# A change to a kernel

A Trainium2 kernel in raw Bass. Each change is traced through the code before it is run; then its result is given, and at the end why.

## The inputs

The reference program's inputs, by name, type and shape:

~~~text
x: float32 [16, 512, 128]
adj: int32 [16, 512, 512]
L0_gnn_W: float32 [128, 128]
L0_gnn_a: float32 [1, 256]
L1_gnn_W: float32 [128, 128]
L1_gnn_a: float32 [256, 1]
L2_gnn_W_w: float32 [128, 128]
L2_gnn_W_b: float32 [128]
L2_gnn_ai_w: float32 [1, 128]
L2_gnn_ai_b: float32 [1]
L2_gnn_aj_w: float32 [1, 128]
L2_gnn_aj_b: float32 [1]
L3_gnn_adj: float32 [1]
L3_gnn_weight: float32 [4, 128, 128]
L3_gnn_bias: float32 [128]
~~~

## The kernel

This version passes the check below. Parts that the changes do not touch are left out, as marked.

~~~python
from contextlib import ExitStack
import concourse.bass as bass
from concourse import mybir
F32 = mybir.dt.float32
BF16 = mybir.dt.bfloat16
I32 = mybir.dt.int32
ALU = mybir.AluOpType
ACT = mybir.ActivationFunctionType
AX = mybir.AxisListType
P = 128
G = 16
N = 512
D = 128
C = N // P
REL = 4
EPS = 1e-5
SLOPE = 0.2
FLOOR = 1e-30
TINY = 1e-37
LAYERS = 3
S1, S2 = 129, 130
FIRST, ALL_STEPS = -4, 2 + G * (LAYERS + 1)
LAST_ATTENTION, ATTENTION_END = G * LAYERS - 4, G * LAYERS + 3
R_EIGHTY, EXPONENT, BIAS, Z, RZ = range(5)
class Item:
    def __init__(self, l, g, r):
        self.l, self.g, self.r, self.b, self.m = l, g, r % 4, r % 2, g % 8
        self.done = g + (G * l + 1)
        self.of_layer = g + 1
def item(n):
    return Item(n // G, n % G, n % G) if n >= 0 else None
def build(nc, x, adj, adj_rows, w_in, w_out, a_in, b2, ab2, w3, b3, out):
    ctx = ExitStack()
    with ctx:
        def sb(name, shape, dt=F32):
            return ctx.enter_context(nc.sbuf_tensor(name, shape, dt))
        def pb(name, shape, dt=F32):
            return ctx.enter_context(nc.psum_tensor(name, shape, dt))
        sems = {}
        def sem(name):
            if name not in sems:
                sems[name] = ctx.enter_context(nc.semaphore(name))
            return sems[name]
        X = sb("X", [P, G, C, D])
        MT = sb("MT", [P, G, C, N], BF16)
# ... lines 46 to 49 left out
        empty_col = sb("empty_col", [P, G, C])
        x_cur = sb("x_cur", [P, C, D])
        xT = sb("xT", [P, 2, N])
        x_sum = sb("x_sum", [P, 2])
        hx = sb("hx", [P, 4, C, 132])
        h_mean = sb("h_mean", [P, 8, D])
        h_scaled = sb("h_scaled", [P, 2, C, 132])
        smax_own = sb("smax_own", [P, 2])
        smax = sb("smax", [P, 2])
        shifts = sb("shifts", [P, 2, 3])
        factors_raw = sb("factors_raw", [P, 2, 3, C])
        factors = sb("factors", [P, 2, 3, C])
        q_rows = sb("q_rows", [P, N])
        edge = sb("edge", [P, C, N])
        PT = sb("PT", [P, 2, C, N])
        col_tmp = sb("col_tmp", [P, 2, 5, C])
        col_full = sb("col_full", [P, G, C])
        residual = sb("residual", [P, 2, C, D])
        lin = residual
        mean_term = sb("mean_term", [P, 2, C, D])
        z_row = sb("z_row", [P, 2, C])
        rz_row = sb("rz_row", [P, 2, C])
        y = sb("y", [P, 2, C, D])
        elu_exp = sb("elu_exp", [P, C, D])
        stats = sb("stats", [P, C, 6])
        mean_var = sb("mean_var", [P, 2, C, 2])
        var_eps = sb("var_eps", [P, 2, C])
        rstd = sb("rstd", [P, 2, C])
# ... lines 78 to 84 left out
        col_sum = sb("col_sum", [P, 2, C])
# ... lines 86 to 95 left out
        bias2_hi = sb("bias2_hi", [P, 130], BF16)
        bias2_mid = sb("bias2_mid", [P, 130], BF16)
        bias2_rest = sb("bias2_rest", [P, 130])
        bias2_parts = sb("bias2_parts", [P, 130], BF16)
        rank_one = sb("rank_one", [P, 2, P], BF16)
        bias2_col = sb("bias2_col", [P, 1])
        bias3 = sb("bias3", [P, D])
        ab2_sb = sb("ab2_sb", [P, 2])
        shift_k = sb("shift_k", [P, 5])
        b2_a = sb("b2_a", [P, 2])
        floor_col = sb("floor_col", [P, 1])
        minus_full = sb("minus_full", [P, G, C])
        flag_int = sb("flag_int", [P, 1], I32)
        xT_ps = pb("xT_ps", [P, N])
        h_ps = pb("h_ps", [P, 2, 512])
        rows_ps = pb("rows_ps", [P, N])
        o_ps = [pb(f"o_ps{b}", [P, C, 256]) for b in range(2)]
        h_all_ps = h_ps[:, :, 0:260].rearrange("p k (c w) -> p k c w", c=2)
        smax_ps, h_mean_ps = h_ps[:, 0, 260:260 + P], h_ps[:, 1, 260:260 + D]
        def h_chunk_ps(c, width):
            return h_ps[:, c // 2, (c % 2) * 130:(c % 2) * 130 + width]
        sums_ps = (xT_ps, rows_ps)
        block = ctx.enter_context(nc.Block())
        def halves_of(chunks):
            return chunks.rearrange("p (k c) w -> p k c w", k=2)
        def pipeline(slot, begin, end, items):
            for n in range(begin, end):
                slot(lambda k, n=n: item(n + k) if n + k < items else None, n)
        def last_layers(attention_slot, relation_slot):
            def slot(at, n):
                if n < ATTENTION_END:
                    attention_slot(lambda k: at(k) if at(k) and at(k).l < LAYERS else None, n)
                relation_slot(lambda k: at(k) if at(k) and at(k).l == LAYERS else None, n)
            return slot
        def halves(it):
            return it.of_layer + (G if it.l == 2 else 0)
        def settle(eng):
            eng.wait_ge(sem("ready"), 1)
        def not_binary(eng):
            eng.wait_ge(sem("flag"), 1)
            return eng.value_load(flag_int[0:1, 0:1], min_val=0, max_val=1) > 0
        @block.sync
        def _(sp):
            def load_x(it):
                sp.dma_start(X[:, it.g, :, :], x[it.g, :, :, :]).then_inc(sem(f"x_in{it.g}"), 16)
# ... lines 141 to 156 left out
        W_IN, B_IN = 16 * 3, 16 * 3
        @block.gpsimd
        def _(pool):
# ... lines 160 to 167 left out
            def load_mask(it):
                pool.dma_start(MT[:, it.g, :, :], adj[it.g, :, :, :]).then_inc(sem(f"mask_in{it.g}"), 16)
            def mean(it):
                if it.l == 2:
                    if it.g >= 2:
                        pool.wait_ge(sem("y_lin"), it.of_layer - 2)
                elif it.g >= 2:
                    pool.wait_ge(sem("residual"), it.done - 2)
                pool.wait_ge(sem("h_mean"), halves(it))
                if it.l == 0:
                    pool.wait_ge(sem("empty_row"), it.of_layer)
                pool.tensor_tensor(mean_term[:, it.b, :, :],
                                   h_mean[:, it.m, :].unsqueeze(1).broadcast_to([P, C, D]),
                                   empty_row[:, it.g, :].unsqueeze(2).broadcast_to([P, C, D]),
                                   ALU.mult).then_inc(sem("mean_raw"), 1)
            def add_residual(it):
                if it.g >= 2:
                    pool.wait_ge(sem("y_sum"), it.done - 2)
                pool.wait_ge(sem(f"x_in{it.g}"), 16)
                pool.wait_ge(sem("mean_raw"), it.done)
                pool.tensor_tensor(residual[:, it.b, :, :], X[:, it.g, :, :], mean_term[:, it.b, :, :],
                                   ALU.add).then_inc(sem("residual"), 1)
            def scale_h(it):
                if it.l == 1:
                    pool.wait_ge(sem("rz_col"), it.of_layer)
                    by, first = col_tmp[:, it.b, RZ, :], 1
                else:
                    pool.wait_ge(sem("factors"), halves(it))
                    by, first = factors[:, it.b, 2, :], 0
                if it.l > 0 or it.g >= 2:
                    pool.wait_ge(sem("att"), it.done - 2)
                pool.tensor_tensor(h_scaled[:, it.b, :, first:1 + D], hx[:, it.r, :, first:1 + D],
                                   by.unsqueeze(2).broadcast_to([P, C, 1 + D - first]),
                                   ALU.mult).then_inc(sem("h_scaled"), 1)
            def find_rstd(it):
                pool.wait_ge(sem("mean_var"), it.done)
                pool.tensor_tensor(var_eps[:, it.b, :], mean_var[:, it.b, :, 1], eps_tile[:], ALU.add)\
                    .then_inc(sem("var_eps"), 1)
                pool.wait_ge(sem("var_eps"), it.done)
                pool.tensor_tensor(rstd[:, it.b, :], var_eps[:, it.b, :], neg_half[:], ALU.pow)\
                    .then_inc(sem("rstd"), 1)
            def find_offset(it):
                pool.tensor_tensor(neg_mean[:, it.b, :], mean_var[:, it.b, :, 0], minus_one[:], ALU.mult)\
                    .then_inc(sem("neg_mean"), 1)
                pool.wait_ge(sem("rstd"), it.done)
                pool.wait_ge(sem("neg_mean"), it.done)
                pool.tensor_tensor(offset[:, it.b, :], neg_mean[:, it.b, :], rstd[:, it.b, :], ALU.mult)\
                    .then_inc(sem("offset"), 1)
            def elu_low(it):
                pool.wait_ge(sem("elu_exp"), it.done - G)
                pool.tensor_tensor(elu_exp[:, :, :], elu_exp[:, :, :], X[:, it.g, :, :], ALU.add)\
                    .then_inc(sem("elu_low"), 1)
            def attention_slot(at, n):
                if at(8) and at(8).l == 0:
                    load_mask(at(8))
                if at(1) and at(1).l != 1:
                    scale_h(at(1))
                if at(-1) and at(-1).l == 1:
                    elu_low(at(-1))
                if at(-1) and at(-1).l == 0:
                    mean(at(-1))
                    add_residual(at(-1))
                if at(1) and at(1).l == 2:
                    mean(at(1))
                if at(-1) and at(-1).l == 2:
                    elu_low(at(-1))
                if at(-2):
                    find_rstd(at(-2))
                    find_offset(at(-2))
                if at(1) and at(1).l == 1:
                    scale_h(at(1))
            def relation_slot(at, n):
                if at(1):
                    it = at(1)
                    pool.wait_ge(sem("y_sum"), it.done - 2)
                    pool.wait_ge(sem("x_new"), it.done - G)
                    pool.tensor_tensor(residual[:, it.b, :, :], X[:, it.g, :, :],
                                       bias3[:, :].unsqueeze(1).broadcast_to([P, C, D]),
                                       ALU.add).then_inc(sem("residual"), 1)
                if at(-1):
                    find_rstd(at(-1))
                    find_offset(at(-1))
            def redo():
                with pool.Fori(0, G) as g:
                    for l in range(LAYERS):
# ... lines 253 to 265 left out
                        else:
                            pool.wait_ge(sem("re_terms"), k)
                            pool.tensor_tensor(h_scaled[:, 0, :, 0:1 + D], hx[:, 0, :, 0:1 + D],
                                               factors[:, 0, 2, :].unsqueeze(2).broadcast_to([P, C, 1 + D]),
                                               ALU.mult).then_inc(sem("re_scaled"), 1)
                            pool.wait_ge(sem("re_empty"), k_outer)
                            pool.tensor_tensor(mean_term[:, 0, :, :],
                                               h_mean[:, 0, :].unsqueeze(1).broadcast_to([P, C, D]),
                                               empty_row[:, 0, :].unsqueeze(2).broadcast_to([P, C, D]),
                                               ALU.mult).then_inc(sem("re_mean"), 1)
                        if l > 0:
                            settle(pool)
# ... lines 278 to 284 left out
                    pool.tensor_tensor(residual[:, 0, :, :], X[:, g, :, :],
                                       bias3[:, :].unsqueeze(1).broadcast_to([P, C, D]),
                                       ALU.add).then_inc(sem("re_residual"), 1)
                    redo_offset(g * (LAYERS + 1) + (LAYERS + 1))
            def redo_offset(k):
# ... lines 290 to 310 left out
        def _(pe):
# ... lines 312 to 318 left out
            def transpose_x(rows):
                for c in range(C):
                    last = pe.transpose(xT_ps[:, c * P:(c + 1) * P], rows[:, c, :], ident[:])
                return last
            def next_transpose(it):
                if it.l > 0 or it.g >= 1:
                    pe.wait_ge(sem("xT"), it.done - 1)
                if it.l == 0:
                    pe.wait_ge(sem(f"x_in{it.g}"), 16)
                else:
                    pe.wait_ge(sem("x_new"), it.done - G)
                transpose_x(X[:, it.g, :, :]).then_inc(sem("xT_ps"), 1)
# ... lines 331 to 344 left out
            def project(it):
                pe.wait_ge(sem("xT"), it.done)
                if it.l > 0 or it.g >= 1:
                    pe.wait_ge(sem("hx"), it.done - 1)
                    pe.wait_ge(sem("smax"), it.done - 1)
                if it.l == 2 and it.g == 0:
                    pe.wait_ge(sem("bias2_parts"), 1)
                last = project_layer(it.l, it.b)
                last.then_inc(sem("h_ps"), 1)
            def spread_max(it):
                pe.wait_ge(sem("smax_own"), it.done)
                pe.transpose(smax_ps, smax_own[:, it.b:it.b + 1].broadcast_to([P, P]), ident[:])\
                    .then_inc(sem("smax_ps"), 1)
            def spread_rows(it):
                if it.l == 1:
                    pe.wait_ge(sem("hx"), it.done)
                else:
                    pe.wait_ge(sem("factors"), halves(it))
                last = item(it.done - 2)
                if last and last.l == 1:
                    pe.wait_ge(sem("edge_lin"), last.of_layer * C)
                elif last:
                    pe.wait_ge(sem("PT"), last.done * C)
                for c in range(C):
                    col = hx[:, it.r, c, S1:S1 + 1] if it.l == 1 else factors[:, it.b, 0, c:c + 1]
                    last = pe.transpose(rows_ps[:, c * P:(c + 1) * P], col.broadcast_to([P, P]), ident[:])
                last.then_inc(sem("rows_ps"), 1)
            def attend(it):
                pe.wait_ge(sem("PT"), it.done * C)
                pe.wait_ge(sem("h_scaled"), it.done)
                if it.done > 2 and item(it.done - 3).l == 0:
                    pe.wait_ge(sem("y_sum"), it.done - 2)
                first = 1 if it.l == 1 else 0
                for ic in range(C):
                    for jc in range(C):
                        last = pe.matmul(o_ps[it.b][:, ic, first:1 + D], PT[:, it.b, jc, ic * P:(ic + 1) * P],
                                         h_scaled[:, it.b, jc, first:1 + D], start=(jc == 0), stop=(jc == C - 1))
                last.then_inc(sem("att"), 1)
            def attention_slot(at, n):
                if at(1):
                    spread_rows(at(1))
                if at(2):
                    spread_max(at(2))
                if n == G + 2:
                    pe.wait_ge(sem("flag_own"), 1)
                    pe.wait_ge(sem("xT"), at(3).done)
                    pe.transpose(xT_ps[:, 0:P], flag_own[:, 0:1].broadcast_to([P, P]), ident[:])\
                        .then_inc(sem("flag_ps"), 1)
                    pe.wait_ge(sem("flag_max"), 1)
                if at(4):
                    next_transpose(at(4))
                if at(3):
                    project(at(3))
                if n == -1:
                    pe.wait_ge(sem("b_in"), B_IN)
                    pe.matmul(o_ps[1][:, 0, 0:2], bias2_col[:, 0:1].broadcast_to([P, P]), a_cols[:, 2, :],
                              start=True, stop=True).then_inc(sem("b2_ps"), 1)
                if at(0):
                    attend(at(0))
            def gather(it):
                pe.wait_ge(sem("split"), it.of_layer)
                if it.g == 0:
                    pe.wait_ge(sem("xT"), G * LAYERS)
                elif it.g == 1:
                    pe.wait_ge(sem("PT"), G * LAYERS * C)
                else:
                    pe.wait_ge(sem("sum_taken"), it.of_layer - 2)
                for jc in range(C):
                    for part in range(3):
# ... lines 414 to 416 left out
            def project_sum(it):
                pe.wait_ge(sem("sum_taken"), it.of_layer)
                if it.g < 2:
                    pe.wait_ge(sem("y_lin"), G - 1 + it.g)
                else:
                    pe.wait_ge(sem("y_sum"), it.done - 2)
                for c in range(C):
                    last = pe.matmul(o_ps[it.b][:, c, 1:1 + D], xT[:, it.b, c * P:(c + 1) * P], w_rel[:, 0, :],
                                     start=True, stop=True)
                last.then_inc(sem("att"), 1)
            def relation_slot(at, n):
                if at(1):
                    gather(at(1))
                if at(0):
                    project_sum(at(0))
# ... lines 432 to 481 left out
        def _(act):
# ... lines 483 to 493 left out
            def take_xT(it):
                act.wait_ge(sem("xT_ps"), it.done)
                if it.l > 0 or it.g >= 2:
                    act.wait_ge(sem("h_ps"), it.done - 2)
                extra = dict(accum_out=x_sum[:, it.b:it.b + 1]) if it.l in (0, 2) else {}
                act.activation(xT[:, it.b, :], xT_ps[:], ACT.Copy, **extra).then_inc(sem("xT"), 1)
            def take_h(it):
                act.wait_ge(sem("h_ps"), it.done)
                if it.l in (0, 2):
                    if it.l > 0 or it.g >= 8:
                        act.wait_ge(sem("mean_raw"), halves(it) - 8)
                    act.activation(h_mean[:, it.m, :], h_mean_ps, ACT.Copy,
                                   scale=1.0 / N).then_inc(sem("h_mean"), 1)
                act.copy(halves_of(hx[:, it.r, :, 1:131]), h_all_ps).then_inc(sem("hx"), 1)
            def node_factors(it):
                act.wait_ge(sem("smax"), it.done)
                act.activation(shifts[:, it.b, :], shift_k[:, 0:3], ACT.Copy, scale=smax[:, it.b:it.b + 1])\
                    .then_inc(sem("shifts"), 1)
                act.wait_ge(sem("shifts"), it.done)
                if it.l > 0 or it.g >= 2:
                    act.wait_ge(sem("PT"), (it.done - 2) * C)
                    act.wait_ge(sem("h_scaled"), it.done - 2)
                raw = factors_raw[:, it.b, :, :]
                act.activation(raw[:, 0, :], hx[:, it.r, :, S1], ACT.Relu, scale=1 - SLOPE,
                               bias=shifts[:, it.b, 0:1])
                act.activation(raw[:, 1, :], hx[:, it.r, :, S2], ACT.Exp, scale=1 - SLOPE,
                               bias=shifts[:, it.b, 1:2])
                act.activation(raw[:, 2, :], hx[:, it.r, :, S2], ACT.Exp, scale=SLOPE,
                               bias=shifts[:, it.b, 2:3]).then_inc(sem("factors_raw"), 1)
                act.wait_ge(sem("factors_raw"), halves(it))
                act.activation(factors[:, it.b, 0, :], raw[:, 0, :], ACT.Exp, scale=-1.0)
                act.activation(factors[:, it.b, 1:3, :], raw[:, 1:3, :], ACT.Identity, bias=floor_col[:, 0:1])\
                    .then_inc(sem("factors"), 1)
            def column_exponents(it):
                act.wait_ge(sem("smax"), it.done)
                act.activation(shifts[:, it.b, 0:2], shift_k[:, 3:5], ACT.Copy, scale=smax[:, it.b:it.b + 1])\
                    .then_inc(sem("shifts"), 1)
                act.wait_ge(sem("shifts"), it.done)
                act.activation(col_tmp[:, it.b, EXPONENT, :], hx[:, it.r, :, S2], ACT.Relu, scale=1 - SLOPE,
                               bias=shifts[:, it.b, 0:1]).then_inc(sem("exponent"), 1)
            def take_rows(it):
                act.wait_ge(sem("rows_ps"), it.done)
                if it.g >= 1:
                    act.wait_ge(sem("edge_lin"), (it.of_layer - 1) * C)
                act.activation(q_rows[:, :], rows_ps[:], ACT.Copy, scale=SLOPE).then_inc(sem("rows_taken"), 1)
            def edges(it, cs):
                if cs[0] == 0:
                    act.wait_ge(sem("col_bias"), it.of_layer)
                for c in cs:
                    act.wait_ge(sem("edge_lin"), it.g * C + (c + 1))
                    act.activation(edge[:, c, :], edge[:, c, :], ACT.Exp, bias=col_tmp[:, it.b, BIAS, c:c + 1],
                                   scale=col_full[:, it.g, c:c + 1]).then_inc(sem("edge"), 1)
            def elu(it):
                if it.l > 1 or it.g >= 1:
                    act.wait_ge(sem("elu_exp"), it.done - (G + 1))
                if it.l == 1:
                    act.wait_ge(sem("att"), it.done)
                    lin_ps = o_ps[it.b][:, :, 1:1 + D]
                    act.activation(elu_low_arg[:, :, :], lin_ps, ACT.Relu, scale=-1.0)\
                        .then_inc(sem("elu_low_arg"), 1)
                else:
                    act.wait_ge(sem("y_lin"), it.of_layer)
                    act.activation(elu_low_arg[:, :, :], lin[:, it.b, :, :], ACT.Relu, scale=-1.0)\
                        .then_inc(sem("elu_low_arg"), 1)
                if it.done > G + 1:
                    act.wait_ge(sem("y_sum"), it.done - 1)
                act.wait_ge(sem("elu_low_arg"), it.done - G)
                act.activation(elu_exp[:, :, :], elu_low_arg[:, :, :], ACT.Exp, scale=-1.0)\
                    .then_inc(sem("elu_exp"), 1)
            def normalize(b, g, offset_sem, done, name):
                act.wait_ge(offset_sem, done)
                for c in range(C):
                    last = act.activation(X[:, g, c, :], y[:, b, c, :], ACT.Identity, bias=offset[:, b, c:c + 1],
                                          scale=rstd[:, b, c:c + 1])
                last.then_inc(sem(name), 1)
            def take_norm(it):
                normalize(it.b, it.g, sem("offset"), it.done, "x_new")
            def flag(it):
                act.wait_ge(sem(f"mask_in{it.g}"), 16)
                if it.g >= 1:
                    act.wait_ge(sem("flag_sum"), it.of_layer - 1)
                act.activation(square_out[:, :], MT[:, it.g, :, :].rearrange("p c i -> p (c i)"), ACT.Square,
                               bias=minus_half[:, 0:1], accum_out=flag_sum[:, it.g, :])\
                    .then_inc(sem("flag_sum"), 1)
            def attention_slot(at, n):
                if at(1) and at(1).l == 1:
                    take_rows(at(1))
                if at(-1) and at(-1).l == 1:
                    elu(at(-1))
                if at(1) and at(1).l == 1:
                    edges(at(1), (0, 1))
                if at(2) and at(2).l in (0, 2):
                    node_factors(at(2))
                if at(2) and at(2).l == 1:
                    column_exponents(at(2))
                if at(-1) and at(-1).l == 2:
                    elu(at(-1))
                if at(1) and at(1).l == 1:
                    edges(at(1), (2, 3))
                if at(-3) and at(-3).l != 1:
                    take_norm(at(-3))
                if at(-2) and at(-2).l == 1:
                    take_norm(at(-2))
                if at(3):
                    take_h(at(3))
                if at(4):
                    take_xT(at(4))
                if n == -1:
                    act.wait_ge(sem("b2_ps"), 1)
                    act.copy(b2_a[:, :], o_ps[1][:, 0, 0:2]).then_inc(sem("b2_a"), 1)
                if at(0) and at(0).l == 0:
                    flag(at(0))
            def relation_slot(at, n):
                if at(3):
                    it = at(3)
                    act.wait_ge(sem("split_rest"), it.of_layer)
                    act.copy(split[:, it.r, 1, :, :], rest[:, it.b, :, :]).then_inc(sem("split_mid"), 1)
                if at(4):
                    it = at(4)
                    act.wait_ge(sem("x_new"), it.done - G)
                    if it.g >= 4:
                        act.wait_ge(sem("sums"), it.of_layer - 4)
                    act.copy(split[:, it.r, 0, :, :], X[:, it.g, :, :]).then_inc(sem("split_hi"), 1)
                if at(1):
                    it = at(1)
                    act.wait_ge(sem("sums"), it.of_layer)
                    if it.g >= 2:
                        act.wait_ge(sem("att"), it.done - 2)
# ... lines 622 to 627 left out
            def redo():
                with act.Fori(0, G) as g:
                    for l in range(LAYERS):
# ... lines 631 to 635 left out
                        if l != 1:
                            act.activation(h_mean[:, 0, :], h_mean_ps, ACT.Copy,
                                           scale=1.0 / N).then_inc(sem("re_h_mean"), 1)
                        act.copy(halves_of(hx[:, 0, :, 1:131]), h_all_ps).then_inc(sem("re_hx"), 1)
                        act.wait_ge(sem("re_smax"), k)
                        k0 = 3 if l == 1 else 0
                        act.activation(shifts[:, 0, 0:3 if l != 1 else 2], shift_k[:, k0:5 if l == 1 else 3], ACT.Copy,
                                       scale=smax[:, 0:1]).then_inc(sem("re_shifts"), 1)
                        act.wait_ge(sem("re_shifts"), k)
                        if l == 1:
                            act.activation(col_tmp[:, 0, EXPONENT, :], hx[:, 0, :, S2], ACT.Relu, scale=1 - SLOPE,
                                           bias=shifts[:, 0, 0:1]).then_inc(sem("re_terms"), 1)
                            act.wait_ge(sem("re_rows"), k)
                            act.activation(q_rows[:, :], rows_ps[:], ACT.Copy, scale=SLOPE)\
                                .then_inc(sem("re_rows_taken"), 1)
                            for c in range(C):
                                act.wait_ge(sem("re_edge_lin"), g * C + (c + 1))
                                act.activation(edge[:, c, :], edge[:, c, :], ACT.Exp, bias=col_tmp[:, 0, BIAS, c:c + 1],
                                               scale=col_full[:, 0, c:c + 1]).then_inc(sem("re_edge"), 1)
                        else:
                            raw = factors_raw[:, 0, :, :]
# ... lines 657 to 660 left out
                            act.activation(raw[:, 2, :], hx[:, 0, :, S2], ACT.Exp, scale=SLOPE,
                                           bias=shifts[:, 0, 2:3]).then_inc(sem("re_raw"), 1)
                            act.wait_ge(sem("re_raw"), g * 2 + (1 if l == 0 else 2))
                            act.activation(factors[:, 0, 0, :], raw[:, 0, :], ACT.Exp, scale=-1.0)
                            act.activation(factors[:, 0, 1:3, :], raw[:, 1:3, :], ACT.Identity, bias=floor_col[:, 0:1])\
                                .then_inc(sem("re_terms"), 1)
                        if l > 0:
# ... lines 668 to 670 left out
                            else:
                                act.wait_ge(sem("re_lin"), g * 2 + 2)
                                high = lin[:, 0, :, :]
                            act.activation(elu_low_arg[:, :, :], high, ACT.Relu, scale=-1.0).then_inc(sem("re_elu_arg"), 1)
                            act.wait_ge(sem("re_elu_arg"), g * 2 + l)
                            act.activation(elu_exp[:, :, :], elu_low_arg[:, :, :], ACT.Exp, scale=-1.0)\
# ... lines 677 to 688 left out
            def redo_norm(g, k):
                settle(act)
                act.wait_ge(sem("re_offset"), k)
                for c in range(C):
                    last = act.activation(X[:, g, c, :], y[:, 0, c, :], ACT.Identity, bias=offset[:, 0, c:c + 1],
                                          scale=rstd[:, 0, c:c + 1])
                last.then_inc(sem("re_x"), 1)
# ... lines 696 to 701 left out
        def _(dve):
# ... lines 703 to 708 left out
            for f, value in enumerate((1 - SLOPE, SLOPE - 1, -SLOPE, 1 - SLOPE, SLOPE)):
                dve.memset(shift_k[:, f:f + 1], value)
            dve.memset(hx[:, :, :, 0:1], 1.0).then_inc(sem("ones"), 1)
            def split_bias2():
                dve.wait_ge(sem("b2_a"), 1)
                dve.tensor_tensor(bias2[:, D:D + 2], b2_a[:, :], ab2_sb[:, :], ALU.add).then_inc(sem("bias2"), 1)
                dve.wait_ge(sem("bias2"), 1)
                dve.tensor_copy(bias2_hi[:, :], bias2[:, :]).then_inc(sem("bias2"), 1)
                dve.wait_ge(sem("bias2"), 2)
                dve.tensor_copy(bias2_parts[0:1, :], bias2_hi[0:1, :])
                dve.tensor_tensor(bias2_rest[:, :], bias2[:, :], bias2_hi[:, :], ALU.subtract)\
                    .then_inc(sem("bias2"), 1)
                dve.wait_ge(sem("bias2"), 3)
                dve.tensor_copy(bias2_mid[:, :], bias2_rest[:, :]).then_inc(sem("bias2"), 1)
                dve.wait_ge(sem("bias2"), 4)
                dve.tensor_copy(bias2_parts[32:33, :], bias2_mid[32:33, :])
                dve.tensor_tensor(bias2_parts[64:65, :], bias2_rest[64:65, :], bias2_mid[64:65, :], ALU.subtract)\
                    .then_inc(sem("bias2_parts"), 1)
            def own_max(it):
                dve.wait_ge(sem("hx"), it.done)
                if it.l == 1:
                    dve.tensor_scalar(col_tmp[:, it.b, R_EIGHTY, :], hx[:, it.r, :, S2], 1 - SLOPE, None,
                                      ALU.mult).then_inc(sem("r_eighty"), 1)
                s = S1 if it.l == 1 else S2
                dve.tensor_reduce(smax_own[:, it.b:it.b + 1], hx[:, it.r, :, s], AX.X, ALU.max)\
                    .then_inc(sem("smax_own"), 1)
            def take_max(it):
                dve.wait_ge(sem("smax_ps"), it.done)
                dve.tensor_reduce(smax[:, it.b:it.b + 1], smax_ps, AX.X, ALU.max).then_inc(sem("smax"), 1)
            def column_terms(it):
                t = col_tmp[:, it.b, :, :]
                dve.wait_ge(sem("exponent"), it.of_layer)
                dve.scalar_tensor_tensor(out=t[:, BIAS, :], in0=t[:, EXPONENT, :], scalar=shifts[:, it.b, 1:2],
                                         in1=minus_full[:, it.g, :], op0=ALU.add, op1=ALU.mult)\
                    .then_inc(sem("col_bias"), 1)
                dve.wait_ge(sem("rows_taken"), it.of_layer)
                for c in range(C):
                    dve.scalar_tensor_tensor(out=edge[:, c, :], in0=rows_ps[:], scalar=t[:, R_EIGHTY, c:c + 1],
                                             in1=q_rows[:, :], op0=ALU.add, op1=ALU.max)\
                        .then_inc(sem("edge_lin"), 1)
            def weights(it, cs):
                if cs[0] == 0:
                    if it.l > 0 or it.g >= 2:
                        dve.wait_ge(sem("att"), it.done - 2)
                    if it.l != 1:
                        dve.wait_ge(sem("rows_ps"), it.done)
                    if it.l == 0:
                        dve.wait_ge(sem(f"mask_in{it.g}"), 16)
                for c in cs:
                    m = MT[:, it.g, c, :]
                    if it.l == 1:
                        dve.wait_ge(sem("edge"), it.g * C + (c + 1))
                        dve.scalar_tensor_tensor(out=PT[:, it.b, c, :], in0=m, scalar=empty_col[:, it.g, c:c + 1],
                                                 in1=edge[:, c, :], op0=ALU.max, op1=ALU.mult,
                                                 accum_out=col_tmp[:, it.b, Z, c:c + 1]).then_inc(sem("PT"), 1)
                    else:
                        extra = dict(accum_out=col_sum[:, it.b, c:c + 1]) if it.l == 0 else {}
                        dve.scalar_tensor_tensor(out=PT[:, it.b, c, :], in0=rows_ps[:],
                                                 scalar=factors[:, it.b, 1, c:c + 1], in1=m, op0=ALU.max,
                                                 op1=ALU.mult, **extra).then_inc(sem("PT"), 1)
            def find_empty_columns(it):
                dve.wait_ge(sem("PT"), it.done * C)
                dve.tensor_scalar(empty_col[:, it.g, :], col_sum[:, it.b, :], 0.0, None, ALU.is_equal)\
                    .then_inc(sem("empty_col"), 1)
            def column_sums(it):
                dve.wait_ge(sem("PT"), it.done * C)
                z = col_tmp[:, it.b, Z, :]
                dve.tensor_scalar(z, z, TINY, None, ALU.max).then_inc(sem("z_col"), 1)
            def column_factors(it):
                dve.wait_ge(sem("z_col"), it.of_layer)
                dve.reciprocal(col_tmp[:, it.b, RZ, :], col_tmp[:, it.b, Z, :]).then_inc(sem("rz_col"), 1)
            def row_sums(it):
                dve.wait_ge(sem("att"), it.done)
                if it.l == 0:
                    dve.tensor_scalar(empty_row[:, it.g, :], o_ps[it.b][:, :, 0], 0.0, None, ALU.is_equal)\
                        .then_inc(sem("empty_row"), 1)
                dve.tensor_scalar(z_row[:, it.b, :], o_ps[it.b][:, :, 0], TINY, None, ALU.max)\
                    .then_inc(sem("z_row"), 1)
            def row_factors(it):
                dve.wait_ge(sem("z_row"), halves(it))
                dve.reciprocal(rz_row[:, it.b, :], z_row[:, it.b, :]).then_inc(sem("rz_row"), 1)
            def take_out(it):
                o = o_ps[it.b]
                if it.l not in (0, 2):
                    dve.wait_ge(sem("att"), it.done)
                if it.l == 2:
                    dve.wait_ge(sem("y_sum"), it.done - 2)
                elif it.l > 0 or it.g >= 2:
                    dve.wait_ge(sem("x_new"), it.done - 2)
                if it.l in (0, 2):
                    dve.wait_ge(sem("rz_row"), halves(it))
                    if it.l == 0:
                        dve.wait_ge(sem("residual"), it.done)
                    else:
                        dve.wait_ge(sem("mean_raw"), halves(it))
                    add, to = (residual, y) if it.l == 0 else (mean_term, lin)
                    for c in range(C):
                        last = dve.scalar_tensor_tensor(out=to[:, it.b, c, :], in0=o[:, c, 1:1 + D],
                                                        scalar=rz_row[:, it.b, c:c + 1], in1=add[:, it.b, c, :],
                                                        op0=ALU.mult, op1=ALU.add)
                    last.then_inc(sem("y_sum" if it.l == 0 else "y_lin"), 1)
                else:
                    dve.wait_ge(sem("residual"), it.of_layer + G)
                    dve.tensor_tensor(y[:, it.b, :, :], o[:, :, 1:1 + D], residual[:, it.b, :, :],
                                      ALU.add).then_inc(sem("y_sum"), 1)
            def add_elu(it):
                dve.wait_ge(sem("elu_low"), it.done - G)
                dve.wait_ge(sem("x_new"), it.done - 2)
                high = o_ps[it.b][:, :, 1:1 + D] if it.l == 1 else lin[:, it.b, :, :]
                dve.scalar_tensor_tensor(out=y[:, it.b, :, :], in0=high, scalar=0.0,
                                         in1=elu_exp[:, :, :], op0=ALU.max, op1=ALU.add).then_inc(sem("y_sum"), 1)
            def moments(b, y_sem, stats_sem, done):
                dve.wait_ge(y_sem, done)
                for c in range(C):
                    last = dve.bn_stats(stats[:, c, :], y[:, b, c, :])
                last.then_inc(stats_sem, 1)
            def mean_and_variance(b, stats_sem, done, name):
                settle(dve)
                dve.wait_ge(stats_sem, done)
                for c in range(C):
                    last = dve.bn_aggr(mean_var[:, b, c, :], stats[:, c, :])
                last.then_inc(sem(name), 1)
            def finish(it):
                if it.l > 0 or it.g >= 1:
                    dve.wait_ge(sem("mean_var"), it.done - 1)
                moments(it.b, sem("y_sum"), sem("stats"), it.done)
            def aggregate(it):
                mean_and_variance(it.b, sem("stats"), it.done, "mean_var")
            def attention_slot(at, n):
                if n == G - 1:
                    dve.wait_ge(sem("empty_col"), G)
                    dve.tensor_scalar(minus_full[:, :, :], empty_col[:, :, :], -1.0, None, ALU.add)
                    dve.tensor_scalar(col_full[:, :, :], empty_col[:, :, :], -1.0, 1.0, ALU.mult, ALU.add)\
                        .then_inc(sem("col_full"), 1)
                    dve.wait_ge(sem("col_full"), 1)
                if n == 0:
                    split_bias2()
                if at(-1) and at(-1).l in (0, 2):
                    row_sums(at(-1))
                if at(2):
                    take_max(at(2))
                if at(-1) and at(-1).l in (0, 2):
                    row_factors(at(-1))
                if at(1) and at(1).l == 1:
                    column_terms(at(1))
                if at(-2) and at(-2).l == 0:
                    take_out(at(-2))
                if at(-1) and at(-1).l == 2:
                    take_out(at(-1))
                if at(-2) and at(-2).l == 2:
                    add_elu(at(-2))
                if at(-2) and at(-2).l != 1:
                    finish(at(-2))
                if at(1):
                    weights(at(1), (0, 1))
                if at(-2) and at(-2).l != 1:
                    aggregate(at(-2))
                if at(-1) and at(-1).l == 1:
                    add_elu(at(-1))
                if at(-1) and at(-1).l == 1:
                    finish(at(-1))
                if at(1):
                    weights(at(1), (2, 3))
                if at(3):
                    own_max(at(3))
                if at(1) and at(1).l == 1:
                    column_sums(at(1))
                if at(-1) and at(-1).l == 1:
                    aggregate(at(-1))
                if at(1) and at(1).l == 0:
                    find_empty_columns(at(1))
                if at(1) and at(1).l == 1:
                    column_factors(at(1))
                if n == G + 1:
                    dve.wait_ge(sem("flag_sum"), G)
                    dve.tensor_reduce(flag_own[:, 0:1], flag_sum[:, :, 0], AX.X, ALU.max).then_inc(sem("flag_own"), 1)
                    dve.wait_ge(sem("flag_ps"), 1)
                    dve.tensor_reduce(flag_own[:, 1:2], xT_ps[:, 0:P], AX.X, ALU.max).then_inc(sem("flag_max"), 1)
                    dve.wait_ge(sem("flag_max"), 1)
                    dve.tensor_scalar(flag_int[:, :], flag_own[:, 1:2], 0.25 * C * N, None, ALU.is_gt)\
                        .then_inc(sem("flag"), 1)
            def relation_slot(at, n):
                if at(-1):
                    take_out(at(-1))
                    finish(at(-1))
                if at(3):
                    it = at(3)
                    dve.wait_ge(sem("split_mid"), it.of_layer)
                    dve.tensor_tensor(split[:, it.r, 2, :, :], rest[:, it.b, :, :], split[:, it.r, 1, :, :],
                                      ALU.subtract).then_inc(sem("split"), 1)
                if at(4):
                    it = at(4)
                    dve.wait_ge(sem("split_hi"), it.of_layer)
                    if it.g >= 2:
                        dve.wait_ge(sem("split"), it.of_layer - 2)
                    dve.tensor_tensor(rest[:, it.b, :, :], X[:, it.g, :, :], split[:, it.r, 0, :, :], ALU.subtract)\
                        .then_inc(sem("split_rest"), 1)
                if at(-1):
                    aggregate(at(-1))
            def redo():
                dve.sem_inc(sem("re_adj_free"), 1)
                with dve.Fori(0, G) as g:
                    dve.wait_ge(sem("re_in"), g * 32 + 32)
                    for l in range(LAYERS):
# ... lines 913 to 918 left out
                        if l == 1:
# ... lines 920 to 922 left out
                            dve.wait_ge(sem("re_mask"), g * 2 + 2)
                            dve.tensor_scalar(MT[:, g, :, :], positive, 1.0, None, ALU.mult).then_inc(sem("re_positive"), 1)
                            dve.tensor_reduce(col_sum[:, 0, :], positive, AX.X, ALU.add)\
                                .then_inc(sem("re_col_sum"), 1)
# ... lines 927 to 936 left out
                        if l == 1:
                            dve.tensor_scalar(col_tmp[:, 0, R_EIGHTY, :], hx[:, 0, :, S2], 1 - SLOPE, None,
                                              ALU.mult).then_inc(sem("re_r_eighty"), 1)
                        dve.tensor_reduce(smax_own[:, 0:1], hx[:, 0, :, S1 if l == 1 else S2], AX.X, ALU.max)\
                            .then_inc(sem("re_own"), 1)
                        dve.wait_ge(sem("re_max_ps"), k)
                        dve.tensor_reduce(smax[:, 0:1], smax_ps, AX.X, ALU.max).then_inc(sem("re_smax"), 1)
                        if l == 1:
                            redo_columns(g, k)
                        else:
                            dve.wait_ge(sem("re_rows"), k)
                            for c in range(C):
                                dve.scalar_tensor_tensor(out=PT[:, 0, c, :], in0=rows_ps[:],
                                                         scalar=factors[:, 0, 1, c:c + 1], in1=MT[:, g, c, :],
                                                         op0=ALU.max, op1=ALU.mult).then_inc(sem("re_PT"), 1)
                            dve.wait_ge(sem("re_att"), k)
                            dve.tensor_scalar(empty_row[:, 0, :], o_ps[0][:, :, 0], 0.0, None, ALU.is_equal)\
# ... lines 954 to 1018 left out
            def redo_moments(k):
                moments(0, sem("re_y"), sem("re_stats"), k)
                mean_and_variance(0, sem("re_stats"), k, "re_mean_var")
# ... lines 1022 to 1025 left out
def kernel(x, adj, L0_gnn_W, L0_gnn_a, L1_gnn_W, L1_gnn_a, L2_gnn_W_w, L2_gnn_W_b, L2_gnn_ai_w, L2_gnn_ai_b,
# ... lines 1027 to 1046 left out
    args = [nc.dram_tensor(name, a.shape, mybir.dt.from_np(a.dtype), kind="ExternalInput").ap()
            for name, a in arrays.items()]
    out = nc.dram_tensor("out", (G, P, C, D), F32, kind="ExternalOutput").ap()
# ... lines 1050 to 1053 left out
~~~

## The check

Each version is built for the chip and then run in the instruction-level simulator with its race detector on. The run must end, and the outputs must be finite and agree with the reference within bounds. A version can fail by a data race, a semaphore race, a deadlock, NaN or inf, wrong values, a read of memory that it has not written, or a refusal by the build. The simulator fills memory that was never written with NaN and refuses most reads of bytes that still belong to an earlier tile. The race detector takes semaphore waits and drains, with what follows from them, as order. Queue order serves between TensorE's matmuls and transposes, except in the row-tile case below; on another engine it does not order a compute instruction's write after an earlier compute instruction's read, whatever the distance. It also counts as data races, when nothing orders them, two engines on one PSUM bank and 32-partition quadrant, reads included; two matmuls from different row tiles of one tiling mode into one bank and quadrant; and two Pool instructions in which different Q7 cores both read or both write the same 16 partitions, the cores being counted from each operand's start partition. A wait on an engine's compute instruction covers its earlier compute instructions. Most reads of SBUF or PSUM bytes last written under another tensor's name are refused, padding included.

## Change 1, to the kernel above

~~~diff
--- before.py
+++ after.py
@@ -21,7 +21,8 @@
 S1, S2 = 129, 130
 FIRST, ALL_STEPS = -4, 2 + G * (LAYERS + 1)
 LAST_ATTENTION, ATTENTION_END = G * LAYERS - 4, G * LAYERS + 3
-R_EIGHTY, EXPONENT, BIAS, Z, RZ = range(5)
+R_EIGHTY, EXPONENT, BIAS, Z, RZ, ABOVE, BELOW, HINGE, WEIGHT = range(9)
+LOWEST, BIG = -430.0, 3e38
 class Item:
     def __init__(self, l, g, r):
         self.l, self.g, self.r, self.b, self.m = l, g, r % 4, r % 2, g % 8
@@ -62,7 +63,7 @@
         q_rows = sb("q_rows", [P, N])
         edge = sb("edge", [P, C, N])
         PT = sb("PT", [P, 2, C, N])
-        col_tmp = sb("col_tmp", [P, 2, 5, C])
+        col_tmp = sb("col_tmp", [P, 2, 9, C])
         col_full = sb("col_full", [P, G, C])
         residual = sb("residual", [P, 2, C, D])
         lin = residual
@@ -105,6 +106,7 @@
         b2_a = sb("b2_a", [P, 2])
         floor_col = sb("floor_col", [P, 1])
         minus_full = sb("minus_full", [P, G, C])
+        big_col = sb("big_col", [P, G, C])
         flag_int = sb("flag_int", [P, 1], I32)
         xT_ps = pb("xT_ps", [P, N])
         h_ps = pb("h_ps", [P, 2, 512])
@@ -357,7 +359,7 @@
                     .then_inc(sem("smax_ps"), 1)
             def spread_rows(it):
                 if it.l == 1:
-                    pe.wait_ge(sem("hx"), it.done)
+                    pe.wait_ge(sem("below"), it.of_layer)
                 else:
                     pe.wait_ge(sem("factors"), halves(it))
                 last = item(it.done - 2)
@@ -366,7 +368,7 @@
                 elif last:
                     pe.wait_ge(sem("PT"), last.done * C)
                 for c in range(C):
-                    col = hx[:, it.r, c, S1:S1 + 1] if it.l == 1 else factors[:, it.b, 0, c:c + 1]
+                    col = col_tmp[:, it.b, BELOW, c:c + 1] if it.l == 1 else factors[:, it.b, 0, c:c + 1]
                     last = pe.transpose(rows_ps[:, c * P:(c + 1) * P], col.broadcast_to([P, P]), ident[:])
                 last.then_inc(sem("rows_ps"), 1)
             def attend(it):
@@ -524,25 +526,16 @@
                 act.activation(factors[:, it.b, 0, :], raw[:, 0, :], ACT.Exp, scale=-1.0)
                 act.activation(factors[:, it.b, 1:3, :], raw[:, 1:3, :], ACT.Identity, bias=floor_col[:, 0:1])\
                     .then_inc(sem("factors"), 1)
-            def column_exponents(it):
-                act.wait_ge(sem("smax"), it.done)
-                act.activation(shifts[:, it.b, 0:2], shift_k[:, 3:5], ACT.Copy, scale=smax[:, it.b:it.b + 1])\
-                    .then_inc(sem("shifts"), 1)
-                act.wait_ge(sem("shifts"), it.done)
-                act.activation(col_tmp[:, it.b, EXPONENT, :], hx[:, it.r, :, S2], ACT.Relu, scale=1 - SLOPE,
-                               bias=shifts[:, it.b, 0:1]).then_inc(sem("exponent"), 1)
+            def column_hinge(it):
+                act.wait_ge(sem("above"), it.of_layer)
+                act.activation(col_tmp[:, it.b, HINGE, :], col_tmp[:, it.b, ABOVE, :], ACT.Exp, scale=SLOPE - 1)\
+                    .then_inc(sem("hinge"), 1)
             def take_rows(it):
                 act.wait_ge(sem("rows_ps"), it.done)
                 if it.g >= 1:
                     act.wait_ge(sem("edge_lin"), (it.of_layer - 1) * C)
-                act.activation(q_rows[:, :], rows_ps[:], ACT.Copy, scale=SLOPE).then_inc(sem("rows_taken"), 1)
-            def edges(it, cs):
-                if cs[0] == 0:
-                    act.wait_ge(sem("col_bias"), it.of_layer)
-                for c in cs:
-                    act.wait_ge(sem("edge_lin"), it.g * C + (c + 1))
-                    act.activation(edge[:, c, :], edge[:, c, :], ACT.Exp, bias=col_tmp[:, it.b, BIAS, c:c + 1],
-                                   scale=col_full[:, it.g, c:c + 1]).then_inc(sem("edge"), 1)
+                act.activation(q_rows[:, :], rows_ps[:], ACT.Exp, scale=SLOPE)
+                act.activation(rows_ps[:], rows_ps[:], ACT.Exp).then_inc(sem("rows_taken"), 1)
             def elu(it):
                 if it.l > 1 or it.g >= 1:
                     act.wait_ge(sem("elu_exp"), it.done - (G + 1))
@@ -580,16 +573,12 @@
                     take_rows(at(1))
                 if at(-1) and at(-1).l == 1:
                     elu(at(-1))
-                if at(1) and at(1).l == 1:
-                    edges(at(1), (0, 1))
                 if at(2) and at(2).l in (0, 2):
                     node_factors(at(2))
                 if at(2) and at(2).l == 1:
-                    column_exponents(at(2))
+                    column_hinge(at(2))
                 if at(-1) and at(-1).l == 2:
                     elu(at(-1))
-                if at(1) and at(1).l == 1:
-                    edges(at(1), (2, 3))
                 if at(-3) and at(-3).l != 1:
                     take_norm(at(-3))
                 if at(-2) and at(-2).l == 1:
@@ -726,26 +715,31 @@
                     .then_inc(sem("bias2_parts"), 1)
             def own_max(it):
                 dve.wait_ge(sem("hx"), it.done)
-                if it.l == 1:
-                    dve.tensor_scalar(col_tmp[:, it.b, R_EIGHTY, :], hx[:, it.r, :, S2], 1 - SLOPE, None,
-                                      ALU.mult).then_inc(sem("r_eighty"), 1)
                 s = S1 if it.l == 1 else S2
                 dve.tensor_reduce(smax_own[:, it.b:it.b + 1], hx[:, it.r, :, s], AX.X, ALU.max)\
                     .then_inc(sem("smax_own"), 1)
             def take_max(it):
                 dve.wait_ge(sem("smax_ps"), it.done)
                 dve.tensor_reduce(smax[:, it.b:it.b + 1], smax_ps, AX.X, ALU.max).then_inc(sem("smax"), 1)
-            def column_terms(it):
-                t = col_tmp[:, it.b, :, :]
-                dve.wait_ge(sem("exponent"), it.of_layer)
-                dve.scalar_tensor_tensor(out=t[:, BIAS, :], in0=t[:, EXPONENT, :], scalar=shifts[:, it.b, 1:2],
-                                         in1=minus_full[:, it.g, :], op0=ALU.add, op1=ALU.mult)\
-                    .then_inc(sem("col_bias"), 1)
+            def node_terms(it):
+                dve.wait_ge(sem("smax"), it.done)
+                if it.g >= 2:
+                    dve.wait_ge(sem("rows_ps"), it.done - 2)
+                dve.tensor_scalar(col_tmp[:, it.b, BELOW, :], hx[:, it.r, :, S1], smax[:, it.b:it.b + 1], LOWEST,
+                                  ALU.subtract, ALU.max).then_inc(sem("below"), 1)
+                dve.tensor_scalar(col_tmp[:, it.b, ABOVE, :], hx[:, it.r, :, S2], smax[:, it.b:it.b + 1], 0.0,
+                                  ALU.add, ALU.max).then_inc(sem("above"), 1)
+            def column_weight(it):
+                dve.wait_ge(sem("hinge"), it.of_layer)
+                dve.tensor_tensor(col_tmp[:, it.b, WEIGHT, :], col_tmp[:, it.b, HINGE, :], big_col[:, it.g, :],
+                                  ALU.max).then_inc(sem("col_weight"), 1)
+            def edges(it):
                 dve.wait_ge(sem("rows_taken"), it.of_layer)
+                dve.wait_ge(sem("col_weight"), it.of_layer)
                 for c in range(C):
-                    dve.scalar_tensor_tensor(out=edge[:, c, :], in0=rows_ps[:], scalar=t[:, R_EIGHTY, c:c + 1],
-                                             in1=q_rows[:, :], op0=ALU.add, op1=ALU.max)\
-                        .then_inc(sem("edge_lin"), 1)
+                    dve.scalar_tensor_tensor(out=edge[:, c, :], in0=q_rows[:, :],
+                                             scalar=col_tmp[:, it.b, WEIGHT, c:c + 1], in1=rows_ps[:],
+                                             op0=ALU.mult, op1=ALU.max).then_inc(sem("edge_lin"), 1)
             def weights(it, cs):
                 if cs[0] == 0:
                     if it.l > 0 or it.g >= 2:
@@ -757,9 +751,9 @@
                 for c in cs:
                     m = MT[:, it.g, c, :]
                     if it.l == 1:
-                        dve.wait_ge(sem("edge"), it.g * C + (c + 1))
+                        dve.wait_ge(sem("edge_lin"), it.g * C + (c + 1))
                         dve.scalar_tensor_tensor(out=PT[:, it.b, c, :], in0=m, scalar=empty_col[:, it.g, c:c + 1],
-                                                 in1=edge[:, c, :], op0=ALU.max, op1=ALU.mult,
+                                                 in1=edge[:, c, :], op0=ALU.max, op1=ALU.min,
                                                  accum_out=col_tmp[:, it.b, Z, c:c + 1]).then_inc(sem("PT"), 1)
                     else:
                         extra = dict(accum_out=col_sum[:, it.b, c:c + 1]) if it.l == 0 else {}
@@ -837,10 +831,9 @@
             def attention_slot(at, n):
                 if n == G - 1:
                     dve.wait_ge(sem("empty_col"), G)
-                    dve.tensor_scalar(minus_full[:, :, :], empty_col[:, :, :], -1.0, None, ALU.add)
-                    dve.tensor_scalar(col_full[:, :, :], empty_col[:, :, :], -1.0, 1.0, ALU.mult, ALU.add)\
-                        .then_inc(sem("col_full"), 1)
-                    dve.wait_ge(sem("col_full"), 1)
+                    dve.tensor_scalar(big_col[:, :, :], empty_col[:, :, :], BIG, None, ALU.mult)\
+                        .then_inc(sem("big_col"), 1)
+                    dve.wait_ge(sem("big_col"), 1)
                 if n == 0:
                     split_bias2()
                 if at(-1) and at(-1).l in (0, 2):
@@ -850,7 +843,9 @@
                 if at(-1) and at(-1).l in (0, 2):
                     row_factors(at(-1))
                 if at(1) and at(1).l == 1:
-                    column_terms(at(1))
+                    edges(at(1))
+                if at(2) and at(2).l == 1:
+                    node_terms(at(2))
                 if at(-2) and at(-2).l == 0:
                     take_out(at(-2))
                 if at(-1) and at(-1).l == 2:
@@ -877,6 +872,8 @@
                     aggregate(at(-1))
                 if at(1) and at(1).l == 0:
                     find_empty_columns(at(1))
+                if at(2) and at(2).l == 1:
+                    column_weight(at(2))
                 if at(1) and at(1).l == 1:
                     column_factors(at(1))
                 if n == G + 1:
~~~

### Trace

1. The diff, hunk by hunk.
 - Constants: `col_tmp` indices ABOVE, BELOW, HINGE and WEIGHT (5 to 8), plus LOWEST and BIG.
 - `col_tmp` grows to `[P, 2, 9, C]`; new SBUF `big_col` `[P, G, C]`.
 - `spread_rows` for layer 1: waits `below` instead of `hx`, and reads `col_tmp[.., BELOW, ..]`.
 - ACT: `column_exponents` becomes `column_hinge` (wait `above`, inc `hinge`); `take_rows` does two Exps, the second in place on `rows_ps`; ACT `edges` removed, with its two calls and `sem("edge")`.
 - DVE: `r_eighty` leaves `own_max`; `column_terms` becomes `node_terms` (`below`, `above`), `column_weight` (`col_weight`) and `edges` (`edge_lin`).
 - `weights` for layer 1: waits `edge_lin`, op1 becomes min.
 - The `n == G - 1` block writes `big_col` instead of `minus_full` and `col_full`.
 - DVE slot order: `edges(at(1))`, `node_terms(at(2))`, later `column_weight(at(2))`.

2. Space and operands. `col_tmp` gains 2*4*4*4 = 128 bytes per partition and `big_col` takes 16*4*4 = 256 bytes. Growth is small. The new DVE `edges` has one PSUM tensor (`rows_ps` as in1) and one SBUF tensor, within the one-PSUM-input limit the Trainium skill gives in "PSUM — Partial Sum Buffer". The ACT write to PSUM is fp32, a 4-byte dtype, so it is legal. PE reads BELOW from SBUF, also legal.

3. Order of `below`, `above` and `hinge`. Take item 16 (l=1, g=0, done=17, of_layer=1), prepared in slot n=14, where at(2) is item 16. DVE runs `take_max`, then `node_terms`, which waits `smax` ≥ 17 and writes BELOW and ABOVE. ACT in slot 14 runs `column_hinge`, waiting `above` ≥ 1. PE in slot 15 runs `spread_rows`, waiting `below` ≥ 1. Each producer is issued in an earlier slot or earlier in the same one.
 For item 24 (b=0, done=25), BELOW was last read by PE for item 22, and `rows_ps` ≥ 23 is waited. ABOVE of item 22 was read by ACT, and DVE waited `hinge` ≥ 7 in `column_weight(22)`. HINGE is rewritten by ACT after `above` ≥ 9, an increment issued after `column_weight(22)`. At item 31 the values are 32, 30 and 16, with the same shape. These buffers are ordered.

4. Can the wait on `hinge` close a cycle? In slot 17, ACT reaches `column_hinge(item 19)` after `elu(at(-1))`, which is item 16. That needs `att` ≥ 17 (PE slot 16) and elu's own ACT increments. Its `y_sum` wait is under `it.done > G + 1`, 17 > 17, so it is skipped here. For item 17 in slot 18 it needs `y_sum` ≥ 17 from DVE slot 17. DVE `add_elu` needs Pool's `elu_low`, which needs ACT's `elu_exp`. None of these waits on item 19's `col_weight`, so no cycle appears.

5. Who writes `big_col` before `column_weight` reads it? The writer is `if n == G - 1: ... dve.tensor_scalar(big_col[:, :, :], empty_col[:, :, :], BIG, None, ALU.mult)`, in slot n=15. The reader is under `if at(2) and at(2).l == 1: column_weight(at(2))`. The first n with item(n+2).l == 1 is n+2 = 16, so n = 14. In that slot DVE waits `hinge` ≥ 1, which ACT supplies in its slot 14, and then executes `in1=big_col[:, 0, :]` through `dve.tensor_tensor(col_tmp[:, it.b, WEIGHT, :], col_tmp[:, it.b, HINGE, :], big_col[:, it.g, :], ALU.max)`.
 The slot-15 block comes after this on the same DVE stream. The old consumer of the block's output, `column_terms(at(1))`, first ran at n=15 just after the block, so the old place was early enough; the new consumer is one slot earlier.
 `big_col` is a name the diff introduces, and its only write in the diff is the slot-15 one. The unseen lines are unchanged and cannot name it. The first trip therefore reads 16 bytes per partition that nothing has written. It happens on every schedule, because both instructions sit on one queue.

6. Consequence of that read. The bytes hold NaN in the simulator. WEIGHT for item 16 takes max(HINGE, NaN); `edges(16)` in slot 15 would multiply it into `edge` and then `PT`. Items from 17 on (slot 15 and later) read `big_col` after the slot-15 write and `dve.wait_ge(sem("big_col"), 1)`, so only graph 0 is touched. The slot-15 write also follows the slot-14 read on DVE with no wait on `col_weight` between, a write after a read that queue order does not cover.

7. The in-place Exp. `act.activation(q_rows[:, :], rows_ps[:], ACT.Exp, scale=SLOPE)` reads `rows_ps`; the next ACT instruction `act.activation(rows_ps[:], rows_ps[:], ACT.Exp)` overwrites all of it. The first carries no increment and nothing is waited between them. Does ACT queue order serve? Under the stated check it does not order a write after an earlier read on an engine other than TensorE. That is a second fault, first met at item 16 in slot 15, after step 5's read, since PE's `spread_rows(16)` is a slot-15 instruction.

8. Remaining places.
 - `rows_ps` between engines: PE's next `spread_rows` waits `edge_lin` of the previous layer-1 item, C counts each, as do `take_rows` and `q_rows`.
 - `edge` rewritten by DVE after `weights` read it: `edges(17)` in slot 16 follows `weights(16, (2, 3))` of slot 15. `column_sums(16)` waited `PT` ≥ 17*C in slot 15, which covers that read.
 - WEIGHT rewritten for item 18 in slot 16 follows `edges(16)`, whose `edge_lin` counts were waited in `weights(16)`.
 - The redo path reads `minus_full` and `col_full` in lines partly left out; nothing is concluded there.
 - Arithmetic: exp(max(p, SLOPE*p + ...)) becomes max of exps, and min against a 0/1 mask replaces a product. With m = 1 and weights above 1, min would clip, but `rows_ps` holds exp of a value ≤ 0 and WEIGHT ≤ 1 for nonempty columns, so edges stay ≤ 1. For an empty column, min(1, large) gives 1. The lower clamp -430 times SLOPE is -86, whose exp is still normal.

9. Weighing. Two faults are certain: the slot-14 read of unwritten `big_col[:, 0, :]`, and the unordered ACT write over `rows_ps` in slot 15, with the DVE write-after-read on `big_col` beside it. The unwritten read comes earliest in execution, before any of the racing writes. The forecast is a failure by reading memory never written; a race report is the next most likely label, and NaN downstream the third.

Verdict before the run: it reads memory that it has not written, or goes out of bounds (chance of passing: 2 in 100).

### Result

The version read memory that it had not written, or went out of bounds.

~~~text
RuntimeError: Attempt to read data for sbuf tensor big_col (id: 69) accessed memory that's uninitialized
~~~

## Trying a fix

Step 5 found the reported fault: `big_col` is read in slot 14 by `column_weight`, before its slot-15 write. The fill needs to fall between item 15's `find_empty_columns` and that read. Step 7's unordered overwrite of `rows_ps` gets a counted wait as well.

~~~diff
--- before.py
+++ after.py
@@ -535,5 +535,6 @@
                 if it.g >= 1:
                     act.wait_ge(sem("edge_lin"), (it.of_layer - 1) * C)
-                act.activation(q_rows[:, :], rows_ps[:], ACT.Exp, scale=SLOPE)
+                act.activation(q_rows[:, :], rows_ps[:], ACT.Exp, scale=SLOPE).then_inc(sem("q_rows"), 1)
+                act.wait_ge(sem("q_rows"), it.of_layer)
                 act.activation(rows_ps[:], rows_ps[:], ACT.Exp).then_inc(sem("rows_taken"), 1)
             def elu(it):
@@ -830,9 +831,4 @@
                 mean_and_variance(it.b, sem("stats"), it.done, "mean_var")
             def attention_slot(at, n):
-                if n == G - 1:
-                    dve.wait_ge(sem("empty_col"), G)
-                    dve.tensor_scalar(big_col[:, :, :], empty_col[:, :, :], BIG, None, ALU.mult)\
-                        .then_inc(sem("big_col"), 1)
-                    dve.wait_ge(sem("big_col"), 1)
                 if n == 0:
                     split_bias2()
@@ -873,4 +869,9 @@
                 if at(1) and at(1).l == 0:
                     find_empty_columns(at(1))
+                if n == G - 2:
+                    dve.wait_ge(sem("empty_col"), G)
+                    dve.tensor_scalar(big_col[:, :, :], empty_col[:, :, :], BIG, None, ALU.mult)\
+                        .then_inc(sem("big_col"), 1)
+                    dve.wait_ge(sem("big_col"), 1)
                 if at(2) and at(2).l == 1:
                     column_weight(at(2))
~~~

In slot 14 item 15's flags are complete, so `empty_col` reaches G before the fill, and `big_col` is written before its first read. The `q_rows` count rises once per layer-1 item and is waited before `rows_ps` is overwritten. It adds one semaphore, while the change retired several. The remaining risk is a left-out redo line that relied on `minus_full` or `col_full` from the removed block, or a second race hidden so far. A pass is likely. Chance of passing: 83 in 100.

The patched version deadlocked.

~~~text
DeadlockException: Deadlock detected!
simulate(): machine quiescent with 7 timeline(s) still parked — deadlock:
  Core 0: ACT waits for an instruction of its own.
  The program has branches, so an instruction said to be still to come may never run.
  Core 0: ACT is stuck at I-4787 (EventSemaphore, just before kernel.py:519): shifts (Sem212) is 17 and must be >= 33. ACT I-4813 (Activation, kernel.py:512) would add 1, but comes 19 instructions after this wait, on the same engine; 14 more instructions would add to it.
  Core 0: SP is stuck at I-8171 (EventSemaphore): barrier_Pool_Activation_PE_DVE_SP_release (Sem97) is 0 and must be >= 1. PL I-8174 (EventSemaphore) would add 4, but comes 349 instructions after I-636, where PL is stuck.
[cut]
~~~

### A second try, on top of the first

The first two faults are gone: the run now passes layer 1, and a miscount they hid shows. The message has ACT short on `shifts`, which is 17 and must be at least 33. Only `node_factors` still increments it: 16 times in layer 0, skipping layer 1, then once for item 32, giving 17. Yet `act.wait_ge(sem("shifts"), it.done)` asks item 32 for 33. The deleted `column_exponents` gave layer 1's 16 increments; the change removed them and left the wait. ACT thus parks before its later increments, and the other printed waiter, SP, at a release barrier, follows; the rest is cut. The wait has to count layers 0 and 2 only, which `halves(it)` does, as for `factors_raw`. Restoring dummy increments would keep dead work. The other printed counts by `done` that are waited past layer 0 keep their layer-1 increments.

~~~diff
--- before.py
+++ after.py
@@ -512,5 +512,5 @@
                 act.activation(shifts[:, it.b, :], shift_k[:, 0:3], ACT.Copy, scale=smax[:, it.b:it.b + 1])\
                     .then_inc(sem("shifts"), 1)
-                act.wait_ge(sem("shifts"), it.done)
+                act.wait_ge(sem("shifts"), halves(it))
                 if it.l > 0 or it.g >= 2:
                     act.wait_ge(sem("PT"), (it.done - 2) * C)
~~~

For layer 0 `halves(it)` equals `done`, so those waits stay as they were; for item 32 it is 17, the value the message shows, and for item 47 it is 32, the total of increments. The wait still covers the item's own write. Layer 2 has not yet run in full, so a race there, or a left-out redo line, may remain hidden; the printed layer-2 waits nevertheless recount without a gap. Chance of passing: 86 in 100.

The patched version passed the check.

The patched version passed; it was not run on a chip. Both reported faults are cured, the unwritten read and the short count, and the new column arithmetic stays. No run shown tells whether this check needed the `q_rows` wait. "needs to fall between" holds only for a fill in one piece: by the code's order a fill per graph in `find_empty_columns`, after a wait on its `empty_col`, would also serve. "first two faults are gone" counts one unproven; "passes layer 1" is false: ACT parked in slot 30, before `elu` of items 30 and 31.

## Why change 1 failed

The check refuses most reads of SBUF that was never written. Before the change, `column_terms(at(1))` first ran in slot 15, after the `n == G - 1` block, so the block's place protected it; `column_weight(at(2))` first reads in slot 14. A wait for a count also needs that many increments: `column_exponents` kept `shifts` level with `done`.

A chip is exposed too: by the code's order, graph 0's WEIGHT could take whatever bytes SBUF held; no run shows it.

The trace in hindsight. Step 5 decided it. Steps 7 and 9 claim more than the runs bear out: step 7 calls the in-place Exp over `rows_ps` "a second fault", and step 9 says "Two faults are certain", but no run shown reports a fault on those two `take_rows` lines or tests them without the added wait. Both steps also place the `big_col` read before that overwrite; the slot numbers do not show it, for no wait orders ACT's slot 15 after that DVE read. Step 6's remark on the slot-15 write after the slot-14 read was not run by itself; the patched version has no such write.

The trace missed the real second fault: step 1 does not list the `shifts` increment lost with `column_exponents`, and no step recounts the wait in `node_factors` at item 32.

To carry over. When a change moves a consumer earlier, find the first read of each table that is filled once, and check that the fill is issued and waited for before it. When a producer block is removed, recount every remaining wait on the semaphores it incremented.
